# A change to a kernel

A Trainium2 kernel in Tile for eight cores. Each change is traced through the code before it is run; then its result is given, and at the end why.

## The inputs

From the reference program:

~~~python
kernel_name = 'mk_flamingo_gated_d2_seqx_r4_ef8174'
~~~

The reference program's inputs, by name, type and shape, before any split over the cores:

~~~text
x: bfloat16 [16, 112, 256]
ctx_1024: bfloat16 [16, 375, 256]
g_xattn: bfloat16 [2]
g_ffn: bfloat16 [2]
L0_xattn_ln_gamma: bfloat16 [256]
L0_xattn_ln_beta: bfloat16 [256]
L0_xattn_w_q: bfloat16 [256, 1024]
L0_xattn_w_kv: bfloat16 [256, 2048]
L0_xattn_w_out: bfloat16 [1024, 256]
L0_xattn_b_out: bfloat16 [256]
L0_xattn_gate: bfloat16 [1]
L0_ffn_w_freq_real: bfloat16 [256, 256]
L0_ffn_w_freq_imag: bfloat16 [256, 256]
L0_ffn_bias: bfloat16 [256]
L1_xattn_Wq: bfloat16 [256, 256]
L1_xattn_bq: bfloat16 [256]
L1_xattn_Wk: bfloat16 [256, 256]
L1_xattn_bk: bfloat16 [256]
L1_xattn_Wv: bfloat16 [256, 256]
L1_xattn_bv: bfloat16 [256]
L1_ffn_scale: bfloat16 [256]
L1_ffn_gate_w: bfloat16 [16, 256]
L1_ffn_gate_b: bfloat16 [16]
L1_ffn_mlp1_w: bfloat16 [16, 512, 256]
L1_ffn_mlp1_b: bfloat16 [16, 512]
L1_ffn_mlp2_w: bfloat16 [16, 256, 256]
L1_ffn_mlp2_b: bfloat16 [16, 256]
~~~

## The kernel

This version passes the check below.

~~~python
import ml_dtypes
import numpy as np
import concourse.bass as bass
from concourse import mybir
CORES = ("core_a", "core_b", "hbm")
BF = mybir.dt.bfloat16
F32 = mybir.dt.float32
FH = mybir.dt.float16
ALU = mybir.AluOpType
ACT = mybir.ActivationFunctionType
NB = 2
S = 112
D = 256
SK = 375
KC = 125
NC3 = 3
NH = 16
E = 16
EPS = 1e-5
def input_shard_spec():
    return {"x": (CORES, None, None), "ctx_1024": (CORES, None, None)}
def _dft_constants():
    n = np.arange(D)
    ang = 2 * np.pi * ((n[:, None] * n[None, :]) % D) / D
    c, s = np.cos(ang), np.sin(ang)
    return np.stack([c, s, -s], axis=1).astype(np.float16)
def kernel(tc, ins, outs):
    nc = tc.nc
    out = outs[0]
    V, SC, PL, PE, SP = nc.vector, nc.scalar, nc.gpsimd, nc.tensor, nc.sync
    dft_d = nc.inline_tensor(_dft_constants(), name="dft_consts")
    ident_d = nc.inline_tensor(np.eye(128).astype(ml_dtypes.bfloat16), name="ident_const")
    with (
        tc.sbuf_pool(name="cst", bufs=1) as cst,
        tc.sbuf_pool(name="wk", bufs=2) as wk,
        tc.psum_pool(name="psum", bufs=5) as psp,
        tc.psum_pool(name="psc", bufs=2) as psc,
        tc.psum_pool(name="psy", bufs=1) as psy,
    ):
        def ps(shape, dt=F32):
            return psp.tile(shape, dt, name="ps", tag="ps")
        def pc(shape, dt=F32):
            return psc.tile(shape, dt, name="pc", tag="pc")
        def ct(shape, dt, name):
            return cst.tile(shape, dt, name=name)
        def colvec(eng, name, dram):
            t = ct([128, 2], BF, name)
            with nc.allow_non_contiguous_dma(reason="small per-partition vector"):
                eng.dma_start(out=t[:], in_=dram[:].rearrange("(k p) -> p k", p=128))
            return t
        def bcast(eng, name, dram, n, parts):
            t = ct([parts, n], BF, name)
            eng.dma_start(out=t[:], in_=dram[:].unsqueeze(0).to_broadcast([parts, n]))
            return t
        ident = ct([128, 128], BF, "ident")
        ctx = ct([KC, NB * NC3, D], BF, "ctx")
        x = ct([S, NB, D], BF, "x")
        wq = ct([128, 2, 1024], BF, "wq")
        wkv = ct([128, 2, 2048], BF, "wkv")
        wout = ct([128, 8, D], BF, "wout")
        SC.dma_start(out=x[:], in_=ins["x"][:, :, :].rearrange("b p d -> p b d"))
        SP.dma_start(out=ident[:], in_=ident_d[:, :])
        SP.dma_start(out=ctx[:], in_=ins["ctx_1024"][:, :, :].rearrange("b (c p) d -> p (b c) d", p=KC))
        gamma = colvec(PL, "gamma", ins["L0_xattn_ln_gamma"])
        beta = colvec(PL, "beta", ins["L0_xattn_ln_beta"])
        SC.dma_start(out=wq[:], in_=ins["L0_xattn_w_q"][:, :].rearrange("(k p) n -> p k n", p=128))
        wkv_d = ins["L0_xattn_w_kv"][:, :].rearrange("(k p) n -> p k n", p=128)
        SP.dma_start(out=wkv[:, :, 0:512], in_=wkv_d[:, :, 0:512])
        SP.dma_start(out=wkv[:, :, 1024:1536], in_=wkv_d[:, :, 1024:1536])
        SP.dma_start(out=wkv[:, :, 512:1024], in_=wkv_d[:, :, 512:1024])
        SP.dma_start(out=wkv[:, :, 1536:2048], in_=wkv_d[:, :, 1536:2048])
        gx = bcast(SC, "gx", ins["g_xattn"], 2, 128)
        gf = bcast(SC, "gf", ins["g_ffn"], 2, 128)
        gt = bcast(SC, "gt", ins["L0_xattn_gate"], 1, 128)
        identh = ct([128, 128], FH, "identh")
        V.tensor_copy(out=identh[:], in_=ident[:])
        nhalf = ct([128, 2], F32, "nhalf")
        V.memset(nhalf[:], -0.5)
        qbd = ct([128, NB, 8, 2, S], FH, "qbd")
        V.memset(qbd[:], 0.0)
        v = ct([KC, NB, NC3, NH, 65], BF, "v")
        V.memset(v[:, :, :, :, 64:65], 1.0)
        v1 = ct([KC, NB, NC3, 257], BF, "v1")
        V.memset(v1[:, :, :, 256:257], 1.0)
        th = ct([128, 5], F32, "th")
        SC.activation(out=th[:, 0:2], in_=gx[:], func=ACT.Tanh)
        SC.activation(out=th[:, 2:4], in_=gf[:], func=ACT.Tanh)
        SC.activation(out=th[:, 4:5], in_=gt[:], func=ACT.Tanh)
        def stats(src):
            st = wk.tile([S, 6], F32, name="bnst")
            V.bn_stats(out=st[:], in_=src)
            mv = wk.tile([S, 2], F32, name="bnmv", bufs=4)
            V.bn_aggr(out=mv[:], in_=st[:])
            return mv
        def rsqrt(src):
            n = src.shape[-1]
            r = wk.tile([S, 2], F32, name="rstd", bufs=4)
            PL.tensor_tensor(out=r[:, 0:n], in0=src, in1=nhalf[0:S, 0:n], op=ALU.pow)
            return r
        def affine(src, a, b):
            t = wk.tile([S, 1], F32, name="veps", bufs=4)
            V.tensor_scalar(out=t[:], in0=src, scalar1=a, scalar2=b, op0=ALU.mult, op1=ALU.add)
            return t
        def normalize(dst, src, mv, r):
            V.tensor_scalar(out=dst, in0=src, scalar1=mv[:, 0:1], scalar2=r, op0=ALU.subtract, op1=ALU.mult)
        def transpose2(src, evac):
            p = pc([128, 2, S], FH)
            for kk in range(2):
                PE.transpose(out=p[:, kk, :], in_=src[:, kk * 128:(kk + 1) * 128], identity=identh[0:S, 0:S])
            evac(p)
        xnT = ct([128, 2, NB, S], FH, "xnT")
        for b in range(NB):
            mv = stats(x[:, b, :])
            ve = affine(mv[:, 1:2], 1.0 + EPS, EPS * EPS)
            r = rsqrt(ve[:])
            xn = wk.tile([S, D], FH, name="xn")
            normalize(xn[:], x[:, b, :], mv, r[:, 0:1])
            def ev(p, b=b):
                for kk in range(2):
                    V.tensor_scalar(out=xnT[:, kk, b, :], in0=p[:, kk, :], scalar1=gamma[:, kk:kk + 1],
                                    scalar2=beta[:, kk:kk + 1], op0=ALU.mult, op1=ALU.add)
            transpose2(xn, ev)
        ctxT = ct([128, 2, NB, SK], BF, "ctxT")
        for b in range(NB):
            for kk in range(2):
                p = ps([128, NC3, 128], BF)
                for c in range(NC3):
                    PE.transpose(out=p[:, c, 0:KC], in_=ctx[:, b * NC3 + c, kk * 128:(kk + 1) * 128],
                                 identity=ident[0:KC, 0:KC])
                cp = V.tensor_copy if kk else SC.copy
                cp(out=ctxT[:, kk, b, :].rearrange("p (c n) -> p c n", c=NC3), in_=p[:, :, 0:KC])
        for o2 in range(4):
            p = ps([128, 2, NB, S])
            for oo in range(2):
                oc = o2 * 2 + oo
                for kk in range(2):
                    PE.matmul(out=p[:, oo, :, :], lhsT=wq[:, kk, oc * 128:(oc + 1) * 128], rhs=xnT[:, kk, :, :],
                              start=kk == 0, stop=kk == 1)
            for hf in range(2):
                rows = slice(hf * 64, hf * 64 + 64)
                cp = V.tensor_copy if hf else SC.copy
                cp(out=qbd[rows, :, o2 * 2:o2 * 2 + 2, hf, :].rearrange("p b o s -> p o b s"), in_=p[rows, :, :, :])
        SP.dma_start(out=wout[:], in_=ins["L0_xattn_w_out"][:, :].rearrange("(k p) n -> p k n", p=128))
        bout = bcast(SP, "bout", ins["L0_xattn_b_out"], D, S)
        dft = ct([128, 2, 3, D], FH, "dft")
        wre = ct([128, 2, D], BF, "wre")
        wim = ct([128, 2, D], BF, "wim")
        SP.dma_start(out=dft[:], in_=dft_d[:, :, :].rearrange("(k p) t n -> p k t n", p=128))
        SP.dma_start(out=wre[:], in_=ins["L0_ffn_w_freq_real"][:, :].rearrange("(k p) n -> p k n", p=128))
        SP.dma_start(out=wim[:], in_=ins["L0_ffn_w_freq_imag"][:, :].rearrange("(k p) n -> p k n", p=128))
        l1wv = ct([128, 2, D], BF, "l1wv")
        SP.dma_start(out=l1wv[:], in_=ins["L1_xattn_Wv"][:, :].rearrange("(k p) n -> p k n", p=128))
        fbias = bcast(PL, "fbias", ins["L0_ffn_bias"], D, S)
        bq = colvec(PL, "bq", ins["L1_xattn_bq"])
        bv = bcast(PL, "bv", ins["L1_xattn_bv"], D, S)
        rsc = colvec(SP, "rsc", ins["L1_ffn_scale"])
        gw = ct([E, D], BF, "gw")
        SP.dma_start(out=gw[:], in_=ins["L1_ffn_gate_w"][:, :])
        b1 = ct([E, 512], BF, "b1")
        SP.dma_start(out=b1[:], in_=ins["L1_ffn_mlp1_b"][:, :])
        gbias = bcast(SP, "gbias", ins["L1_ffn_gate_b"], E, S)
        b2 = ct([128, D], BF, "b2")
        V.memset(b2[:], 0.0)
        SP.dma_start(out=b2[0:E, :], in_=ins["L1_ffn_mlp2_b"][:, :])
        l1wqT = ct([128, 2, D], BF, "l1wqT")
        SP.dma_start_transpose(out=l1wqT[:], in_=ins["L1_xattn_Wq"][:, :])
        l1wkT = ct([128, 2, D], BF, "l1wkT")
        SP.dma_start_transpose(out=l1wkT[:], in_=ins["L1_xattn_Wk"][:, :])
        EG = 4
        w1T, w2T = [], []
        w1d = ins["L1_ffn_mlp1_w"][:, :, :].rearrange("e i h -> (e i) h")
        w2d = ins["L1_ffn_mlp2_w"][:, :, :].rearrange("e h i -> (e h) i")
        for g in range(E // EG):
            t1 = ct([128, 2, EG * 512], BF, f"w1T{g}")
            SP.dma_start_transpose(out=t1[:], in_=w1d[g * EG * 512:(g + 1) * EG * 512, :])
            t2 = ct([128, 2, EG * 256], BF, f"w2T{g}")
            SP.dma_start_transpose(out=t2[:], in_=w2d[g * EG * 256:(g + 1) * EG * 256, :])
            w1T.append(t1)
            w2T.append(t2)
        c0 = ct([128, 1], F32, "c0")
        PL.tensor_tensor(out=c0[:], in0=th[:, 0:1], in1=th[:, 4:5], op=ALU.mult)
        c1, c2, c3 = th[:, 2:3], th[:, 1:2], th[:, 3:4]
        def scaled(name, src, c):
            t = ct([S, D], F32, name)
            PL.tensor_scalar(out=t[:], in0=src[:], scalar1=c[0:S, :], scalar2=None, op0=ALU.mult)
            return t
        bout_s = scaled("bout_s", bout, c0)
        xb0 = []
        for b in range(NB):
            t = ct([S, D], F32, f"xb0_{b}")
            PL.tensor_tensor(out=t[:], in0=x[:, b, :], in1=bout_s[:], op=ALU.add)
            xb0.append(t)
        fb_s = scaled("fb_s", fbias, c1)
        bv_s = scaled("bv_s", bv, c2)
        kT = ct([128, NB, 8, SK], FH, "kT")
        x1s, x1fs = [None] * NB, [None] * NB
        def attention(b):
            pT = wk.tile([KC, 8 * NC3 * 2 * S + 16], BF, name="pT", tag=f"pT{b}", bufs=1)
            V.memset(pT[:, 8 * NC3 * 2 * S:], 0.0)
            att = wk.tile([S, NH, 64], FH, name="att")
            def kproj(oc):
                p = ps([128, SK])
                for kk in range(2):
                    PE.matmul(out=p[:], lhsT=wkv[:, kk, oc * 128:(oc + 1) * 128], rhs=ctxT[:, kk, b, :],
                              start=kk == 0, stop=kk == 1)
                V.tensor_copy(out=kT[:, b, oc, :], in_=p[:])
            def vproj(i):
                hf, c = divmod(i, NC3)
                p = ps([KC, 8, 64])
                for kk in range(2):
                    PE.matmul(out=p[:], lhsT=ctxT[:, kk, b, c * KC:(c + 1) * KC],
                              rhs=wkv[:, kk, 1024 + hf * 512:1024 + (hf + 1) * 512], start=kk == 0, stop=kk == 1)
                cp = V.tensor_copy if i % 2 else SC.copy
                cp(out=v[:, b, c, hf * 8:hf * 8 + 8, 0:64], in_=p[:])
            def scores(u):
                p = ps([KC, 2, 2 * S])
                for t in range(2):
                    pr, c = divmod(u * 2 + t, NC3)
                    PE.matmul(out=p[:, t, :], lhsT=kT[:, b, pr, c * KC:(c + 1) * KC], rhs=qbd[:, b, pr, :, :],
                              start=True, stop=True)
                SC.activation(out=pT[:, u * 4 * S:(u + 1) * 4 * S], in_=p[:].rearrange("p a s -> p (a s)"),
                              func=ACT.Exp, scale=0.125)
            def values(g):
                p = ps([128, 4, 65])
                for hh in range(4):
                    h = g * 4 + hh
                    for c in range(NC3):
                        off = ((h // 2) * NC3 + c) * 2 * S + (h % 2) * S
                        PE.matmul(out=p[:, hh, :], lhsT=pT[:, off:off + 128], rhs=v[:, b, c, h, :],
                                  start=c == 0, stop=c == 2)
                rc = wk.tile([S, 4], F32, name="rc")
                V.reciprocal(out=rc[:], in_=p[0:S, :, 64])
                V.tensor_tensor(out=att[:, g * 4:g * 4 + 4, :], in0=p[0:S, :, 0:64],
                                in1=rc[:].unsqueeze(2).to_broadcast([S, 4, 64]), op=ALU.mult)
            kproj(0)
            kproj(1)
            for pr2 in range(4):
                for u in range(pr2 * 3, pr2 * 3 + 3):
                    scores(u)
                if pr2 < 3:
                    kproj(2 * pr2 + 2)
                    kproj(2 * pr2 + 3)
                if pr2 < 2:
                    for i in range(NC3):
                        vproj(pr2 * NC3 + i)
                if pr2:
                    values(pr2 - 1)
            values(3)
            attT = wk.tile([128, 8, S], FH, name="attT")
            af = att[:].rearrange("p h d -> p (h d)")
            for q in range(2):
                p = ps([128, 4, S], FH)
                for j in range(4):
                    jj = q * 4 + j
                    PE.transpose(out=p[:, j, :], in_=af[:, jj * 128:(jj + 1) * 128], identity=identh[0:S, 0:S])
                V.tensor_copy(out=attT[:, q * 4:q * 4 + 4, :], in_=p[:])
            p = ps([S, D])
            for j in range(8):
                PE.matmul(out=p[:], lhsT=attT[:, j, :], rhs=wout[:, j, :], start=j == 0, stop=j == 7)
            x1 = ct([S, D], F32, f"x1_{b}")
            V.scalar_tensor_tensor(out=x1[:], in0=p[:], scalar=c0[0:S, :], in1=xb0[b][:], op0=ALU.mult, op1=ALU.add)
            x1f = ct([S, D], F32, f"x1f_{b}")
            PL.tensor_tensor(out=x1f[:], in0=x1[:], in1=fb_s[:], op=ALU.add)
            x1s[b], x1fs[b] = x1, x1f
        arT = ct([128, 2, D], FH, "arT")
        aiT = ct([128, 2, D], FH, "aiT")
        mm = ct([128, 2, D], FH, "mm")
        wqk = ct([128, 2, D], FH, "wqk")
        bqk = ct([128, 2], F32, "bqk")
        gwT = ct([128, 2, E], BF, "gwT")
        b1T = ct([128, 4, E], F32, "b1T")
        b1m = ct([128, 4, E], F32, "b1m")
        def spectral_matrix():
            for oc in range(2):
                for dst, t0, t1 in ((arT, (wre, 0), (wim, 1)), (aiT, (wim, 0), (wre, 2))):
                    p = ps([128, D])
                    n = 0
                    for w, t in (t0, t1):
                        for kk in range(2):
                            PE.matmul(out=p[:], lhsT=w[:, kk, oc * 128:(oc + 1) * 128], rhs=dft[:, kk, t, :],
                                      start=n == 0, stop=n == 3)
                            n += 1
                    SC.copy(out=dst[:, oc, :], in_=p[:])
            for nk in range(2):
                p = ps([128, D])
                n = 0
                for a, t in ((arT, 0), (aiT, 2)):
                    for kk in range(2):
                        PE.matmul(out=p[:], lhsT=a[:, kk, nk * 128:(nk + 1) * 128], rhs=dft[:, kk, t, :],
                                  start=n == 0, stop=n == 3)
                        n += 1
                SC.mul(out=mm[:, nk, :], in_=p[:], mul=1.0 / D)
        def score_matrix():
            p = ps([128, 2, D])
            for oc in range(2):
                for kk in range(2):
                    PE.matmul(out=p[:, oc, :], lhsT=l1wqT[:, kk, oc * 128:(oc + 1) * 128], rhs=l1wkT[:, kk, :],
                              start=kk == 0, stop=kk == 1)
            SC.copy(out=wqk[:], in_=p[:])
            p = ps([128, 2])
            for oc in range(2):
                for kk in range(2):
                    PE.matmul(out=p[:, oc:oc + 1], lhsT=l1wkT[:, kk, oc * 128:(oc + 1) * 128], rhs=bq[:, kk:kk + 1],
                              start=kk == 0, stop=kk == 1)
            V.tensor_copy(out=bqk[:], in_=p[:])
        def keys_values(b):
            for c in range(NC3):
                p = ps([KC, D])
                for kk in range(2):
                    PE.matmul(out=p[:], lhsT=ctxT[:, kk, b, c * KC:(c + 1) * KC], rhs=l1wv[:, kk, :],
                              start=kk == 0, stop=kk == 1)
                SC.copy(out=v1[:, b, c, 0:256], in_=p[:])
        def small_transposes():
            p = ps([128, 6, E], BF)
            for kk in range(2):
                PE.transpose(out=p[:, kk, :], in_=gw[:, kk * 128:(kk + 1) * 128], identity=ident[0:E, 0:E])
            b1v = b1[:].rearrange("e (j i t) -> e j t i", j=2, t=2)
            for j in range(2):
                for t in range(2):
                    PE.transpose(out=p[:, 2 + j * 2 + t, :], in_=b1v[:, j, t, :], identity=ident[0:E, 0:E])
            V.tensor_copy(out=gwT[:], in_=p[:, 0:2, :])
            V.tensor_copy(out=b1T[:], in_=p[:, 2:6, :])
            V.tensor_scalar(out=b1m[:], in0=p[:, 2:6, :], scalar1=-7.0, scalar2=None, op0=ALU.add)
        tT = ct([128, 2, NB, S], FH, "tT")
        rT = ct([128, NB, S], BF, "rT")
        gbc = ct([128, NB, E, S], BF, "gbc")
        xrs = [None] * NB
        last_exp = [None] * NB
        last_pool = [None]
        def chain(b):
            mv = stats(x1s[b][:])
            ve = affine(mv[:, 1:2], 1.0, EPS)
            r = rsqrt(ve[:])
            xn = wk.tile([S, D], FH, name="xn")
            normalize(xn[:], x1s[b][:], mv, r[:, 0:1])
            nT = wk.tile([128, 2, S], FH, name="nT")
            transpose2(xn, lambda p: V.tensor_copy(out=nT[:], in_=p[:]))
            p = pc([S, D])
            for kk in range(2):
                PE.matmul(out=p[:], lhsT=nT[:, kk, :], rhs=mm[:, kk, :], start=kk == 0, stop=kk == 1)
            x2 = ct([S, D], F32, f"x2_{b}")
            V.scalar_tensor_tensor(out=x2[:], in0=p[:], scalar=c1[0:S, :], in1=x1fs[b][:], op0=ALU.mult, op1=ALU.add)
            x2v = ct([S, D], F32, f"x2v_{b}")
            PL.tensor_tensor(out=x2v[:], in0=x2[:], in1=bv_s[:], op=ALU.add)
            mv = stats(x2[:])
            ve = affine(mv[:, 1:2], 1.0, EPS)
            r = rsqrt(ve[:])
            xn = wk.tile([S, D], FH, name="xn")
            normalize(xn[:], x2[:], mv, r[:, 0:1])
            nT = wk.tile([128, 2, S], FH, name="nT")
            transpose2(xn, lambda p: V.tensor_copy(out=nT[:], in_=p[:]))
            q1T = wk.tile([128, 2, S], FH, name="q1T")
            p = pc([128, 2, S])
            for oc in range(2):
                for kk in range(2):
                    PE.matmul(out=p[:, oc, :], lhsT=wqk[:, kk, oc * 128:(oc + 1) * 128], rhs=nT[:, kk, :],
                              start=kk == 0, stop=kk == 1)
            for oc in range(2):
                V.tensor_scalar(out=q1T[:, oc, :], in0=p[:, oc, :], scalar1=bqk[:, oc:oc + 1], scalar2=None, op0=ALU.add)
            p = pc([KC, NC3, S])
            for c in range(NC3):
                for kk in range(2):
                    PE.matmul(out=p[:, c, :], lhsT=ctxT[:, kk, b, c * KC:(c + 1) * KC], rhs=q1T[:, kk, :],
                              start=kk == 0, stop=kk == 1)
            p1 = wk.tile([KC, NC3, S], BF, name="p1")
            last_exp[b] = SC.activation(out=p1[:], in_=p[:], func=ACT.Exp, scale=1.0 / 16.0)
            p = pc([S, 257])
            for c in range(NC3):
                PE.matmul(out=p[:], lhsT=p1[:, c, :], rhs=v1[:, b, c, :], start=c == 0, stop=c == 2)
            rc = wk.tile([S, 1], F32, name="rc1")
            V.reciprocal(out=rc[:], in_=p[:, 256:257])
            rc2 = wk.tile([S, 1], F32, name="rc2")
            V.tensor_tensor(out=rc2[:], in0=rc[:], in1=c2[0:S, :], op=ALU.mult)
            x3 = ct([S, D], F32, f"x3_{b}")
            V.scalar_tensor_tensor(out=x3[:], in0=p[:, 0:256], scalar=rc2[:], in1=x2v[:], op0=ALU.mult, op1=ALU.add)
            mv = stats(x3[:])
            ve2 = wk.tile([S, 2], F32, name="ve2")
            V.tensor_scalar(out=ve2[:, 0:1], in0=mv[:, 1:2], scalar1=1.0 + EPS, scalar2=EPS * EPS, op0=ALU.mult, op1=ALU.add)
            V.tensor_scalar(out=ve2[:, 1:2], in0=mv[:, 1:2], scalar1=1.0, scalar2=EPS, op0=ALU.mult, op1=ALU.add)
            r = rsqrt(ve2[:])
            xn = wk.tile([S, D], FH, name="xn")
            normalize(xn[:], x3[:], mv, r[:, 0:1])
            def ev(p):
                for kk in range(2):
                    V.tensor_scalar(out=tT[:, kk, b, :], in0=p[:, kk, :], scalar1=rsc[:, kk:kk + 1], scalar2=None, op0=ALU.mult)
            transpose2(xn, ev)
            p = pc([S, E])
            for kk in range(2):
                PE.matmul(out=p[:], lhsT=tT[:, kk, b, :], rhs=gwT[:, kk, :], start=kk == 0, stop=kk == 1)
            g = wk.tile([S, E], F32, name="glog")
            V.tensor_tensor(out=g[:], in0=p[:], in1=gbias[:], op=ALU.add)
            m8 = wk.tile([S, 8], F32, name="m8")
            V.max(out=m8[:], in_=g[:])
            gm = wk.tile([S, E], F32, name="gm")
            V.tensor_scalar(out=gm[:], in0=g[:], scalar1=m8[:, 0:1], scalar2=None, op0=ALU.subtract)
            ge = wk.tile([S, E], F32, name="ge")
            V.tensor_scalar(out=ge[:], in0=g[:], scalar1=m8[:, 3:4], scalar2=None, op0=ALU.is_ge)
            ex = wk.tile([S, E], F32, name="ex")
            last_exp[b] = SC.activation(out=ex[:], in_=gm[:], func=ACT.Exp)
            exm = wk.tile([S, E], F32, name="exm")
            sm = wk.tile([S, 1], F32, name="sm")
            V.scalar_tensor_tensor(out=exm[:], in0=ex[:], scalar=1.0, in1=ge[:], op0=ALU.mult, op1=ALU.mult, accum_out=sm[:])
            rs = wk.tile([S, 1], F32, name="rs")
            V.reciprocal(out=rs[:], in_=sm[:])
            rt = wk.tile([S, 128], BF, name="rt")
            V.memset(rt[:, E:], 0.0)
            V.tensor_scalar(out=rt[:, 0:E], in0=exm[:], scalar1=rs[:], scalar2=None, op0=ALU.mult)
            p = pc([128, S], BF)
            PE.transpose(out=p[:], in_=rt[:], identity=ident[0:S, 0:S])
            V.tensor_copy(out=rT[:, b, :], in_=p[:])
            for e4 in range(E // 4):
                p = pc([128, 4, S])
                for t in range(4):
                    e = e4 * 4 + t
                    PE.matmul(out=p[:, t, :], lhsT=ident[:, e:e + 1].to_broadcast([128, 128]), rhs=rT[:, b, :], start=True, stop=True)
                SC.mul(out=gbc[:, b, e4 * 4:e4 * 4 + 4, :], in_=p[:], mul=1.0 / 1.702)
            n3 = wk.tile([S, D], F32, name="n3")
            PL.tensor_scalar(out=n3[:], in0=x3[:], scalar1=mv[:, 0:1], scalar2=r[:, 1:2], op0=ALU.subtract, op1=ALU.mult)
            n3c = wk.tile([S, D], F32, name="n3c")
            PL.tensor_scalar(out=n3c[:], in0=n3[:], scalar1=c3[0:S, :], scalar2=None, op0=ALU.mult)
            xr = ct([S, D], F32, f"xr_{b}")
            PL.tensor_tensor(out=xr[:], in0=n3c[:], in1=x3[:], op=ALU.add)
            xrs[b] = xr
        yb = psy.tile([S, NB, D], F32, name="yb")
        ys = [yb[:, b, :] for b in range(NB)]
        left = [E] * NB
        def order_after(inst, first):
            tc.add_manual_dep(inst.ins, first.ins.name,
                              mybir.DependencyInfo(mybir.DependencyClass.NoSync, mybir.DependencyReason.DATA),
                              reason="one activation table set at a time")
        def expert(e, bs, silu):
            nb = len(bs)
            b0 = bs[0]
            n = nb * S
            w1 = w1T[e // EG][:].rearrange("p k (e i t) -> p k e t i", e=EG, t=2)
            w2 = w2T[e // EG][:].rearrange("p k (e h) -> p k e h", e=EG)
            el = e % EG
            if nb == 1:
                p = ps([128, 2, 2, n])
                hp = [p[:, 0, :, :], p[:, 1, :, :]]
            else:
                hp = [ps([128, 2, n])[:], ps([128, 2, n])[:]]
            for t in (1, 0):
                for j in range(2):
                    for kk in range(2):
                        PE.matmul(out=hp[t][:, j, :], lhsT=w1[:, kk, el, t, j * 128:(j + 1) * 128],
                                  rhs=tT[:, kk, b0:b0 + nb, :], start=kk == 0, stop=kk == 1)
            def wt(nm):
                return wk.tile([128, 2, n], BF, name=nm, bufs=3)[:]
            gl, li, sg, l1, s1, s2 = wt("gl"), wt("li"), wt("sg"), wt("l1"), wt("s1"), wt("s2")
            for j in range(2):
                SC.activation(out=li[:, j, :], in_=hp[1][:, j, :], func=ACT.Relu, bias=b1m[:, j * 2 + 1, e:e + 1])
            V.tensor_scalar(out=l1, in0=li, scalar1=0.0, scalar2=8.0, op0=ALU.min, op1=ALU.add)
            gb = gbc[:, b0:b0 + nb, e, :].unsqueeze(1).to_broadcast([128, 2, nb, S])
            last_pool[0] = PL.tensor_tensor(out=s1.rearrange("p j (b s) -> p j b s", b=nb), in0=l1.rearrange("p j (b s) -> p j b s", b=nb),
                             in1=gb, op=ALU.mult)
            for j in range(2):
                V.tensor_scalar(out=gl[:, j, :], in0=hp[0][:, j, :], scalar1=b1T[:, j * 2, e:e + 1], scalar2=7.0,
                                op0=ALU.add, op1=ALU.min)
            if silu:
                a = SC.activation(out=sg, in_=gl, func=ACT.Silu, scale=1.702)
                order_after(a, last_exp[NB - 1])
            else:
                th1, u = wt("th1"), wt("u")
                SC.activation(out=th1, in_=gl, func=ACT.Tanh, scale=0.851)
                V.tensor_scalar(out=u, in0=th1, scalar1=0.851, scalar2=0.851, op0=ALU.mult, op1=ALU.add)
                V.tensor_tensor(out=sg, in0=u, in1=gl, op=ALU.mult)
            V.tensor_tensor(out=s2, in0=sg, in1=s1, op=ALU.mult)
            for i, b in enumerate(bs):
                left[b] -= 1
                for j in range(2):
                    PE.matmul(out=ys[b], lhsT=s2[:, j, i * S:(i + 1) * S], rhs=w2[:, j, el, :],
                              start=False, stop=(left[b] == 0 and j == 1), skip_group_check=True)
        GROUPS = [list(range(8))]
        res = [ct([S, D], BF, f"res{b}") for b in range(NB)]
        every = [wk.tile([S, 8, D], BF, name=f"every{b}", tag=f"pT{b}", bufs=1) for b in range(NB)]
        def start_y(b):
            PE.matmul(out=ys[b], lhsT=rT[:, b, :], rhs=b2[:], start=False, stop=False, skip_group_check=True)
        def finish(b):
            V.scalar_tensor_tensor(out=res[b][:], in0=ys[b], scalar=c3[0:S, :], in1=xrs[b][:], op0=ALU.mult, op1=ALU.add)
        zz = ct([1, 640], BF, "zz")
        V.memset(zz[:], 0.0)
        PE.matmul(out=yb[:], lhsT=zz[:, 0:S], rhs=zz[:, 128:640], start=True, stop=False, skip_group_check=True)
        attention(0)
        spectral_matrix()
        score_matrix()
        keys_values(0)
        small_transposes()
        chain(0)
        attention(1)
        keys_values(1)
        chain(1)
        K = 8
        start_y(0)
        start_y(1)
        for e in range(K):
            expert(e, [0], False)
        tc.hold_ready_signals(GROUPS, last_pool[0].ins)
        with tc.collective(replica_groups=GROUPS, shared_outs=[t[:] for t in every], sems=NB) as cc:
            incs = []
            for e in range(K, E):
                expert(e, [0, 1], True)
            finish(0)
            incs.append(cc.remote_dma_broadcast_einops(every[0][:], res[0][:], remote_sem=cc.sems[0], repeat="R p f -> S p R f"))
            for e in range(K):
                expert(e, [1], True)
            finish(1)
            incs.append(cc.remote_dma_broadcast_einops(every[1][:], res[1][:], remote_sem=cc.sems[1], repeat="R p f -> S p R f"))
            for b in range(NB):
                cc.wait_inc(cc.sems[b], incs[b], acquire=[every[b][:]])
        for b in range(NB):
            SP.dma_start(out=out[:, :, :].rearrange("(r b) p d -> b p r d", b=NB)[b], in_=every[b][:])
~~~

## The check

Each version is built for the chip and then run in the instruction-level simulator with its race detector on. The run must end, and the outputs must be finite and agree with the reference within bounds. A version can fail by a data race, a semaphore race, a deadlock, NaN or inf, wrong values, a read of memory that it has not written, or a refusal by the build. The simulator fills memory that was never written with NaN and refuses most reads of bytes that still belong to an earlier tile. Tile gives a tile its slot at its first write; tiles of one tag take their slots in the order in which the code first writes them, while other ready work may be reordered; a deadlock over slots is found when the kernel is built.

## Change 1, to the kernel above

~~~diff
--- before.py
+++ after.py
@@ -495,6 +495,11 @@
         start_y(1)
         for e in range(K):
             expert(e, [0], False)
+        flg = ct([1, 1], mybir.dt.int32, "flg")
+        V.tensor_scalar(out=flg[:], in0=xrs[1][0:1, 0:1], scalar1=1e30, scalar2=None, op0=ALU.is_ge)
+        bad = nc.values_load(flg[:], min_val=0, max_val=1)
+        with tc.If(bad > 0):
+            chain(1)
         tc.hold_ready_signals(GROUPS, last_pool[0].ins)
         with tc.collective(replica_groups=GROUPS, shared_outs=[t[:] for t in every], sems=NB) as cc:
             incs = []
~~~

### Trace

1. The diff has one hunk, after `expert(e, [0], False)`.
 - `flg = ct([1, 1], int32, "flg")`: a new 4-byte tile in `cst`.
 - `V.tensor_scalar(out=flg[:], in0=xrs[1][0:1, 0:1], ... is_ge)`: reads one fp32 of `xr_1`.
 - `nc.values_load(flg[:], min_val=0, max_val=1)`: SBUF word to a register value.
 - `with tc.If(bad > 0): chain(1)`: traces `chain(1)` a second time. It touches `pc` banks, `wk` tags, `cst` tags `x2_1`, `x2v_1`, `x3_1`, `xr_1`, slices of `tT`, `rT`, `gbc`, and the Python lists `xrs`, `last_exp`.

2. Is the flag defined before it is read? `xr_1` was written by `PL.tensor_tensor(out=xr[:], in0=n3c[:], in1=x3[:], ...)` in the first `chain(1)`. At that moment `xrs[1]` is that first tile. The op has SBUF operands on VectorE at partition 0, and the Trainium skill says VectorE compute is fp32 internally, so a 0 or 1 is exact in int32. The load reads `flg` after its one write. This part is sound.

3. Which way does the branch go? `xr` is `x3` plus a tanh-scaled normalised `x3`, so its size is of the order of the residual stream, far below 1e30. `is_ge` gives 0, `bad > 0` is false, and the body does not execute at run time. Tracing still executes every Python line of `chain(1)`.

4. Do repeated `cst` tags block? The pool has `bufs=1`, so the second `x2_1`, `x2v_1`, `x3_1` and `xr_1` each need the first tile's release. The last reader of old `xr_1` is the flag op, before the branch. Old `x2_1`, `x2v_1` and `x3_1` have all readers inside the first `chain(1)`. No accessor of an old tile comes after the new tile's first write, so no slot cycle shows. The `wk` tags `xn`, `nT`, `bnmv` and `rstd` rotate over released tiles in the same way. The two `pc` slots are also free of later readers.

5. Which handles survive the branch? The traced body ends with `xr = ct([S, D], F32, f"xr_{b}")` and `xrs[b] = xr`. After the `with`, `xrs[1]` names tile number two of tag `xr_1`; `xrs[0]` is unchanged. The only writer of tile two is `PL.tensor_tensor(out=xr[:], in0=n3c[:], in1=x3[:], op=ALU.add)` inside the branch.

6. Who reads tile two? `finish(1)` runs `V.scalar_tensor_tensor(out=res[b][:], in0=ys[b], scalar=c3[0:S, :], in1=xrs[b][:], ...)` with b=1, reading 112 partitions by 256 fp32. This read lies outside the branch and executes always. With `bad` equal to 0, no instruction has written those bytes under the second tile's name. With one slot for the tag they lie at the first tile's address and still hold its data.

7. Could the old values make this harmless? Numerically they would be the correct `xr_1`. The check, however, refuses most reads of bytes that still belong to an earlier tile, and these bytes were last written as the first `xr_1`. Were the new tile placed elsewhere, the bytes would be unwritten NaN. Either way the read is not covered by an executed write.

8. Are the shared tiles affected likewise? `tT[:, kk, 1, :]`, `rT[:, 1, :]` and `gbc[:, 1, ...]` are slices of tiles created once outside `chain`. The skipped body leaves the first writes in place under the same handles, so experts 8 to 15 on `[0, 1]` and 0 to 7 on `[1]` read proper data.

9. Does `last_exp[1]` matter? It now holds the in-branch Exp on `gm`, and `order_after(a, last_exp[NB - 1])` adds a NoSync edge from it to each Silu outside. How the builder treats an edge leaving an If is not shown; it could be dropped or refused. That stays a risk, not a finding. `last_pool[0]` is still the Pool multiply of expert 7, and `chain` does not set it.

10. Is space or a PSUM group disturbed? `flg` adds one small padded slot and the other tags are reused. `yb` in `psy` is not written by `chain`, so its open accumulation group keeps its bits.

11. The strongest fault is the read of step 6: it follows from the branch being false and occurs on every schedule, on all eight cores. A refusal by the builder over the register load or step 9's edge would come earlier but is not shown by the lines. The forecast is that `finish(1)` reads a tile never written in the run, its bytes still belonging to the earlier `xr_1`.

Verdict before the run: it reads memory that it has not written, or goes out of bounds (chance of passing: 18 in 100).

### Result

The version read memory that it had not written, or went out of bounds.

~~~text
concourse.bass_interp.WorkerFailure: Worker process crashed during simulation: 1 (exit code 1), 2 (exit code 1), 3 (exit code 1), 4 (exit code 1), 6 (exit code 1), 7 (exit code 1)
Worker 1 raised RuntimeError: Attempt to read data for sbuf tensor xr_1_1434 (id: 271) accessed memory that's potentially conflicting with
- xr_1_1049 (line 45, id: 170)
(The other workers' errors are in this exception's `raised`, and on stderr.)
~~~

## Trying a fix

Step 6 found this fault: xr_1_1434 (id 271) is the second tile of tag xr_1, and xr_1_1049 (line 45, id 170) is the first. A repair must give `finish(1)` one tile that holds on both paths, so the second `chain(1)` should rewrite the first.

~~~diff
--- before.py
+++ after.py
@@ -419,5 +419,5 @@
             n3c = wk.tile([S, D], F32, name="n3c")
             PL.tensor_scalar(out=n3c[:], in0=n3[:], scalar1=c3[0:S, :], scalar2=None, op0=ALU.mult)
-            xr = ct([S, D], F32, f"xr_{b}")
+            xr = xrs[b] if xrs[b] is not None else ct([S, D], F32, f"xr_{b}")
             PL.tensor_tensor(out=xr[:], in0=n3c[:], in1=x3[:], op=ALU.add)
             xrs[b] = xr
~~~

With `bad` equal to 0, `finish(1)` now reads the tile that the first `chain(1)` wrote. `x2_1`, `x2v_1` and `x3_1` are read only inside the branch, and `tT`, `rT` and `gbc` were already rewritten in place, so no similar stale handle remains. No space is added. The failing version built and reached simulation, which makes a refusal of the `last_exp` edge unlikely. The remaining risk is a fault in the final broadcast that the crash hid. Chance of passing: 88 in 100.

The patched version passed the check.

The run confirms that reusing the first `xr_1` mends the read in `finish(1)`; the patched version was not run on a chip. A taken arm still rewrites `xr_1`, and the change loses nothing. The patch corrects the tile that `finish(1)` names, but tag `xr_1` has one slot in both versions, so the instructions work on the same bytes and only the check is quieted. "no similar stale handle remains" holds for tiles; `last_exp[1]` still names the arm's Exp, but it serves only as the source of a NoSync edge and no data is read through it.

## Why change 1 failed

The rule comes from the stated check: it refuses most reads of bytes that still belong to an earlier tile, such as this one under a later tile's name. A tile that is read after a runtime `If`, by a read that the check covers, therefore needs an executed write on each path that reaches the read; one write before the `If` serves both paths. Before the change `chain(1)` was traced once, outside any `If`, so the tile that `finish(1)` reads always had an executed write.

On a chip the skipped arm would most likely leave the correct first `xr_1` values in that slot, so only the checker objects; a chip was not run.

The trace in hindsight. The forecast was right. Steps 5 to 7 decided it, and they hold. Step 7's first case, the old bytes in one slot, is the one the message names; its NaN alternative did not arise.

The message comes from simulation, so the doubts in steps 9 and 11 about a build refusal over `values_load` or the Silu edge are settled: the version was built. Step 9 rested on builder behaviour that is not printed. The patched version still asks for the edge from the arm's Exp and passed, so the request brought no failure there either. Whether the builder kept the edge or dropped it is not shown.

To carry over. When a Python helper is traced again inside a runtime `If`, check each handle it rebinds in outer lists: a read after the block that also runs when the arm is skipped, and that the check covers, must not name a tile whose only writer is in the arm.
